# A change to a kernel

A Trainium2 kernel in Tile for eight cores. Each change is traced through the code before it is run; then its result is given, and at the end why.

## The inputs

From the reference program:

~~~python
kernel_name = 'mk_flamingo_gated_d1_seqx_r2_72094f'
~~~

The reference program's inputs, by name, type and shape, before any split over the cores:

~~~text
x: bfloat16 [8, 512, 512]
ctx_1024: bfloat16 [8, 120, 512]
g_xattn: bfloat16 [1]
g_ffn: bfloat16 [1]
L0_xattn_Wq: bfloat16 [512, 512]
L0_xattn_bq: bfloat16 [512]
L0_xattn_Wk: bfloat16 [512, 512]
L0_xattn_bk: bfloat16 [512]
L0_xattn_Wv: bfloat16 [512, 512]
L0_xattn_bv: bfloat16 [512]
L0_xattn_We: bfloat16 [8, 512, 512]
L0_xattn_be: bfloat16 [8, 512]
L0_xattn_Wo: bfloat16 [512, 512]
L0_xattn_bo: bfloat16 [512]
L0_ffn_w_gate: bfloat16 [512, 8]
L0_ffn_w_expert: bfloat16 [512, 512]
L0_ffn_b_expert: bfloat16 [512]
~~~

## The kernel

This version passes the check below.

~~~python
import concourse.bass as bass
import concourse.tile as tile
from concourse import mybir
from concourse import libnrt
from concourse.libnrt import PhysicalAddress
ALU = mybir.AluOpType
AF = mybir.ActivationFunctionType
AX = mybir.AxisListType
BF = mybir.dt.bfloat16
F32 = mybir.dt.float32
ALL = ("core_a", "core_b", "hbm")
D = 512
NK = 120
H = 16
CAP = 100
EPS = 1e-5
SCALE = 1.0 / (32.0 ** 0.5)
def input_shard_spec():
    return {
        "x": (ALL, None, None),
        "ctx_1024": (ALL, None, None),
        "L0_xattn_We": (None, None, ALL),
    }
def _target(arm, rank):
    lg = arm.logical - arm.logical % 8 + rank
    return PhysicalAddress.from_phys(libnrt.logical_to_physical_core_id(lg, arm.node_id_4))
def _engines(arm, dst):
    fab = libnrt.fabric_of("TRN2")
    return fab.get_dma_mask(arm.pa.rid, int(arm.pa.se_id), dst.rid, int(dst.se_id))
def _split_engines(arm):
    left = list(range(16))
    reach = {}
    for r in range(8):
        m = _engines(arm, _target(arm, r))
        reach[r] = [e for e in range(16) if m >> e & 1]
    masks = {}
    for r in sorted(range(8), key=lambda r: len(reach[r])):
        mine = [e for e in left if e in reach[r]][:2]
        assert len(mine) == 2
        for e in mine:
            left.remove(e)
        masks[r] = (1 << mine[0]) | (1 << mine[1])
    return masks
def _arrivals(arm, rank):
    src = _target(arm, rank)
    m = libnrt.fabric_of("TRN2").get_dma_mask(src.rid, int(src.se_id), arm.pa.rid, int(arm.pa.se_id))
    return bin(m).count("1")
def kernel(tc: tile.TileContext, ins: dict, outs: list) -> None:
    nc = tc.nc
    out = outs[0]
    out_v = out.rearrange("b (j p) d -> p b j d", p=128)
    ET = mybir.EngineType
    PE, ACT, DVE, POOL, SP = nc.tensor, nc.scalar, nc.vector, nc.gpsimd, nc.sync
    GROUPS = [list(range(8))]
    GW = D + 9
    NS = 2 + 3 + 7
    with (
        tc.sbuf_pool(name="const", bufs=1) as cp,
        tc.sbuf_pool(name="rot", bufs=2) as rp,
        tc.psum_pool(name="psE", bufs=4) as psE,
        tc.psum_pool(name="psS", bufs=2) as psS,
        tc.psum_pool(name="psM", bufs=2) as psM,
        tc.manual_schedule(engines={ET.PE, ET.Activation, ET.DVE, ET.Pool, ET.SP}),
    ):
        WG = cp.tile([128, 4, GW], BF, name="WG")
        cnt_all = cp.tile([32, 32], BF, name="cnt_all")
        gath = cp.tile([128, 8, 4, D], BF, name="gath")
        gfin = cp.tile([128, 8, 4, D], BF, name="gfin")
        cc_cm = tc.collective(replica_groups=GROUPS, shared_outs=[WG[:], cnt_all[:], gath[:], gfin[:]], sems=NS)
        cc = cc_cm.__enter__()
        s_wg, s_cnt = cc.sems[0:2]
        s_x1 = cc.sems[2:5]
        s_fin = [None] + list(cc.sems[5:12])
        def T(shape, dt, name):
            return cp.tile(shape, dt, name=name)
        xs = T([128, 4, D], BF, "xs")
        xv = ins["x"].rearrange("b (j p) d -> p (b j) d", p=128)
        def load_w(name, eng):
            t = T([128, 4, D], BF, "sb_" + name)
            eng.dma_start(out=t[:], in_=ins[name].rearrange("(c p) d -> p c d", p=128))
            return t
        SP.dma_start(out=xs[:, 0:2, :], in_=xv[:, 0:2, :])
        SP.dma_start(out=xs[:, 2:4, :], in_=xv[:, 2:4, :])
        Wq = load_w("L0_xattn_Wq", SP)
        Wes = T([128, 8, 4, 64], BF, "Wes")
        SP.dma_start(out=Wes[:], in_=ins["L0_xattn_We"].rearrange("e (p q) d -> p e q d", q=4))
        Wo = load_w("L0_xattn_Wo", SP)
        ctx = T([NK, D], BF, "ctx")
        SP.dma_start(out=ctx[:], in_=ins["ctx_1024"].rearrange("b k d -> (b k) d"))
        Wk = load_w("L0_xattn_Wk", SP)
        Wv = load_w("L0_xattn_Wv", SP)
        bv_bc = T([NK, D], BF, "bv_bc")
        SP.dma_start(out=bv_bc[:], in_=ins["L0_xattn_bv"][:].unsqueeze(0).to_broadcast([NK, D]))
        Wx = load_w("L0_ffn_w_expert", SP)
        gg = T([128, 2], BF, "gg")
        ACT.dma_start(out=gg[:, 0:1], in_=ins["g_xattn"][:].unsqueeze(0).to_broadcast([128, 1]))
        ACT.dma_start(out=gg[:, 1:2], in_=ins["g_ffn"][:].unsqueeze(0).to_broadcast([128, 1]))
        be = T([8, D], BF, "be")
        ACT.dma_start(out=be[:], in_=ins["L0_xattn_be"][:, :])
        bqk = T([12, 128], BF, "bqk")
        ACT.dma_start(out=bqk[0:4, :], in_=ins["L0_xattn_bo"].rearrange("(c p) -> c p", p=128))
        ACT.dma_start(out=bqk[4:8, :], in_=ins["L0_xattn_bq"].rearrange("(c p) -> c p", p=128))
        ACT.dma_start(out=bqk[8:12, :], in_=ins["L0_xattn_bk"].rearrange("(c p) -> c p", p=128))
        ones = T([128, 128], BF, "ones")
        wz = T([128, D], BF, "wz")
        DVE.memset(ones[:], 1.0)
        DVE.memset(wz[:], 0.0)
        ident = T([128, 128], BF, "ident")
        POOL.affine_select(out=ident[:], in_=ones[:], pattern=[[-1, 128]], compare_op=ALU.is_equal,
                           fill=0.0, base=0, channel_multiplier=1)
        Wg9 = T([128, 4, 9], BF, "Wg9")
        POOL.memset(Wg9[:], 1.0 / 512)
        POOL.dma_start(out=Wg9[:, :, 0:8], in_=ins["L0_ffn_w_gate"].rearrange("(c p) e -> p c e", p=128))
        bo_row = T([1, D], BF, "bo_row")
        POOL.dma_start(out=bo_row[:], in_=ins["L0_xattn_bo"][:].unsqueeze(0))
        nhalf = T([128, 4], F32, "nhalf")
        phalf = T([128, 4], F32, "phalf")
        POOL.memset(nhalf[:], -0.5)
        POOL.memset(phalf[:], 0.5)
        nsel = T([128, 4, 128], BF, "nsel")
        nsel0 = T([128, 4, 4], BF, "nsel0")
        neg16 = T([128, 4, 4], BF, "neg16")
        DVE.memset(neg16[:], -1.0)
        POOL.affine_select(out=nsel0[:], in_=neg16[:], pattern=[[-32, 4], [-1, 4]], compare_op=ALU.is_equal,
                           fill=0.0, base=0, channel_multiplier=1)
        nsel1 = T([128, 4], F32, "nsel1")
        KT = T([128, 4, 128], BF, "KT")
        DVE.memset(KT[:], 0.0)
        V = T([NK, H, 33], BF, "V")
        DVE.memset(V[:], 1.0)
        negone = T([128, 128], BF, "negone")
        DVE.memset(negone[:], -1.0)
        L32 = T([128, 32], BF, "L32")
        DVE.memset(L32[:], 0.0)
        DVE.memset(L32[:, 0:1], -1.0)
        eight = T([1, 128], BF, "eight")
        DVE.memset(eight[:], 8.0)
        def keep_warm(n, pool=psM, tag="M"):
            warm = pool.tile([128, D], F32, name="warm", tag=tag)
            for _ in range(n):
                PE.matmul(warm[:], lhsT=ones[:], rhs=wz[:], start=True, stop=True)
        keep_warm(9)
        tg = T([128, 2], F32, "tg")
        ACT.activation(out=tg[:], in_=gg[:], func=AF.Tanh)
        tg8 = T([128, 1], F32, "tg8")
        ACT.mul(tg8[:], tg[:, 0:1], 0.125)
        def transposes(dst, src, evacs, strided=False):
            for half in range(2):
                ps = psE.tile([128, 2, D], BF, name="tp", tag="E")
                for k in range(2):
                    c = half * 2 + k
                    for o in range(4):
                        s = src[:, o, c::4] if strided else src[:, o, c * 128:(c + 1) * 128]
                        PE.transpose(ps[:, k, o * 128:(o + 1) * 128], s, ident[:])
                if evacs[half] is ACT:
                    ACT.copy(dst[:, half * 2:half * 2 + 2, :], ps[:])
                else:
                    evacs[half].tensor_copy(dst[:, half * 2:half * 2 + 2, :], ps[:])
        st1 = T([128, 4, 6], F32, "st1")
        mv1 = T([128, 4, 2], F32, "mv1")
        rs1 = T([128, 4], F32, "rs1")
        xn = T([128, 4, D], BF, "xn")
        for j in range(4):
            DVE.bn_stats(out=st1[:, j, :], in_=xs[:, j, :])
        for j in range(4):
            DVE.bn_aggr(out=mv1[:, j, :], in_=st1[:, j, :])
        DVE.tensor_scalar(out=rs1[:], in0=mv1[:, :, 1], scalar1=EPS, scalar2=None, op0=ALU.add)
        DVE.tensor_reduce(out=nsel1[:].unsqueeze(2), in_=nsel0[:].rearrange("p i c -> p c i"), axis=AX.X, op=ALU.add)
        POOL.tensor_tensor(out=rs1[:], in0=rs1[:], in1=nhalf[:], op=ALU.pow)
        nmx = T([128, 4, 128], BF, "nmx")
        POOL.memset(nmx[:], 0.0)
        POOL.tensor_copy(nsel[:], nsel1[:].unsqueeze(2).to_broadcast([128, 4, 128]))
        Sx = T([128, 4, 128], BF, "Sx")
        POOL.memset(Sx[:], 0.0)
        wgt8 = T([128, 8], F32, "wgt8")
        for e in range(8):
            POOL.memset(wgt8[:, e:e + 1], float(8 - e))
        bemb = T([128, 4, 128], BF, "bemb")
        cvTb = T([128, 4, 128], BF, "cvTb")
        WqT = T([128, 4, D], BF, "WqT")
        transposes(WqT, Wq, [ACT, ACT])
        wem = psS.tile([128, 4, 65], F32, name="wem", tag="S")
        for e in range(8):
            PE.matmul(wem[:, :, 0:64], lhsT=ident[:], rhs=Wes[:, e], start=(e == 0), stop=(e == 7))
        for q in range(4):
            PE.matmul(wem[:, q, 64:65], lhsT=be[:, q::4], rhs=ones[0:8, 0:1], start=True, stop=True)
        Wem = T([128, 4, 65], BF, "Wem")
        for j in range(4):
            DVE.tensor_scalar(out=xn[:, j, :], in0=xs[:, j, :], scalar1=mv1[:, j, 0:1], scalar2=rs1[:, j:j + 1],
                              op0=ALU.subtract, op1=ALU.mult)
        ACT.copy(Wem[:], wem[:])
        bT = psS.tile([128, 12], BF, name="bT", tag="S")
        PE.transpose(bT[:], bqk[:], ident[0:12, 0:12])
        xnT = T([128, 4, D], BF, "xnT")
        transposes(xnT, xn, [ACT, DVE])
        bT_s = T([128, 12], F32, "bT_s")
        DVE.tensor_copy(bT_s[:], bT[:])
        WoT = T([128, 4, D], BF, "WoT")
        transposes(WoT, Wo, [ACT, DVE], strided=True)
        bo_t = T([128, 4], F32, "bo_t")
        DVE.tensor_scalar(out=bo_t[:], in0=bT_s[:, 0:4], scalar1=tg[:, 0:1], scalar2=None, op0=ALU.mult)
        QT = T([128, 4, D], BF, "QT")
        def q_proj(c):
            ps = psM.tile([128, D], F32, name="q_ps", tag="M")
            for dc in range(4):
                PE.matmul(ps[:], lhsT=WqT[:, dc, c * 128:(c + 1) * 128], rhs=xnT[:, dc, :], start=(dc == 0), stop=(dc == 3))
            ACT.activation(out=QT[:, c, :], in_=ps[:], func=AF.Identity, bias=bT_s[:, 4 + c:5 + c], scale=1.0)
        q_proj(0)
        ctxT = T([128, 4, NK], BF, "ctxT")
        cps = psS.tile([128, 4, NK], BF, name="cps", tag="S")
        for c in range(4):
            PE.transpose(cps[:, c, :], ctx[:, c * 128:(c + 1) * 128], ident[0:NK, 0:NK])
        DVE.tensor_copy(ctxT[:], cps[:])
        q_proj(1)
        WkT = T([128, 4, D], BF, "WkT")
        transposes(WkT, Wk, [DVE, DVE])
        q_proj(2)
        k_ps = psS.tile([128, 4, NK], F32, name="k_ps", tag="S")
        for c in range(4):
            for dc in range(4):
                PE.matmul(k_ps[:, c, :], lhsT=WkT[:, dc, c * 128:(c + 1) * 128], rhs=ctxT[:, dc, :],
                          start=(dc == 0), stop=(dc == 3))
        DVE.tensor_tensor(out=KT[:, :, 0:NK], in0=k_ps[:], in1=bT_s[:, 8:12].unsqueeze(2).to_broadcast([128, 4, NK]), op=ALU.add)
        q_proj(3)
        WvT = T([128, 4, D], BF, "WvT")
        transposes(WvT, Wv, [DVE, ACT])
        nmT = T([128, 4, 128], BF, "nmT")
        JS = [slice(j * 128, (j + 1) * 128) for j in range(4)]
        ST, PT, OP, ON, OTs, X1T, YP = {}, {}, {}, {}, {}, {}, {}
        def scores(j, part, pool, tag):
            ss = {i: pool.tile([128, 4, NK], F32, name="s_ps", tag=tag) for i in part}
            for c in range(4):
                for i in part:
                    PE.matmul(ss[i][:, c, :], lhsT=QT[32 * i:32 * i + 32, c, JS[j]], rhs=KT[32 * i:32 * i + 32, c, 0:NK],
                              start=True, stop=True)
            for i in part:
                DVE.tensor_reduce(out=nmx[:, j, 32 * i:32 * i + 4].unsqueeze(2), in_=ss[i][:], axis=AX.X, op=ALU.max)
        def maxT(j):
            ps = psS.tile([128, 128], BF, name="m_ps", tag="S")
            PE.transpose(ps[:], nmx[:, j, :], ident[:])
            ACT.copy(nmT[:, j, :], ps[:])
        def scoresT_a(j):
            st = [psE.tile([128, 4, 128], F32, name="st_ps", tag="E") for _ in range(4)]
            for c in range(4):
                for i in range(4):
                    PE.matmul(st[i][:, c, :], lhsT=KT[32 * i:32 * i + 32, c, :], rhs=QT[32 * i:32 * i + 32, c, JS[j]],
                              start=(c == 0), stop=False)
            maxT(j)
            ST[j] = st
            PT[j] = rp.tile([NK, 4, 4, 128], BF, name="PT")
        def scoresT_b(j):
            for c in range(4):
                for i in range(4):
                    PE.matmul(ST[j][i][:, c, :], lhsT=nsel[32 * i:32 * i + 4, c, :], rhs=nmT[32 * i:32 * i + 4, j, :],
                              start=False, stop=(c == 3))
        def exps(j, i):
            ACT.activation(out=PT[j][:, i], in_=ST[j][i][0:NK], func=AF.Exp, scale=SCALE)
        def attn_out(j):
            on = rp.tile([128, 4, 4, 32], BF, name="On")
            for hh in range(2):
                ps = psM.tile([128, 8, 33], F32, name="o_ps", tag="M")
                for k in range(8):
                    c, i = hh * 2 + k // 4, k % 4
                    PE.matmul(ps[:, k, :], lhsT=PT[j][:, i, c, :], rhs=V[:, 4 * c + i, :], start=True, stop=True)
                rec = rp.tile([128, 8, 1], F32, name="rec")
                DVE.reciprocal(rec[:], ps[:, :, 32:33])
                DVE.tensor_tensor(out=on[:, hh * 2:hh * 2 + 2].rearrange("p c i d -> p (c i) d"), in0=ps[:, :, 0:32],
                                  in1=rec[:].to_broadcast([128, 8, 32]), op=ALU.mult)
            ON[j] = on
        def attn_outT(j):
            ps = psM.tile([128, 4, 128], BF, name="ot_ps", tag="M")
            for c in range(4):
                PE.transpose(ps[:, c, :], ON[j][:, c].rearrange("p i d -> p (i d)"), ident[:])
            ot = rp.tile([128, 4, 128], BF, name="OT")
            ACT.copy(ot[:], ps[:])
            OTs[j] = ot
        x1 = T([128, 4, D], BF, "x1")
        lgr = T([128, 4, 9], F32, "lgr")
        ssq = T([128, 4], F32, "ssq")
        msq = T([128, 4], F32, "msq")
        rs2 = T([128, 4], F32, "rs2")
        ve2 = T([128, 4], F32, "ve2")
        def logits(j):
            ps = psS.tile([128, 9], F32, name="gl_ps", tag="S")
            for c in range(4):
                PE.matmul(ps[:], lhsT=xT[:, c, JS[j]], rhs=Wg9[:, c, :], start=(c == 0), stop=False)
            for c in range(4):
                PE.matmul(ps[:], lhsT=OTs[j][:, c, :], rhs=WG[:, c, D:GW], start=False, stop=(c == 3))
            DVE.tensor_tensor(out=lgr[:, j, :], in0=ps[:], in1=gcs[:, 1, :], op=ALU.add)
            POOL.tensor_copy(Sx[:, j, 0::32], lgr[:, j, 8:9].to_broadcast([128, 4]))
        def x1_mm(j):
            ps = psM.tile([128, D], F32, name="x1_ps", tag="M")
            for c in range(4):
                PE.matmul(ps[:], lhsT=OTs[j][:, c, :], rhs=WG[:, c, 0:D], start=(c == 0), stop=(c == 3))
            return ps
        def x1_add(j, ps):
            DVE.tensor_add(x1[:, j, :], ps[:], xb[:, j, :])
        def x1_sq(j):
            junk = rp.tile([128, D], BF, name="junk")
            ACT.activation(out=junk[:], in_=x1[:, j, :], func=AF.Square, accum_out=ssq[:, j:j + 1])
        def x1_var(j):
            js = slice(j, j + 1)
            POOL.tensor_tensor(out=msq[:, js], in0=lgr[:, j, 8:9], in1=lgr[:, j, 8:9], op=ALU.mult)
            POOL.tensor_scalar(out=ve2[:, js], in0=ssq[:, js], scalar1=1.0 / D, scalar2=EPS, op0=ALU.mult, op1=ALU.add)
            POOL.tensor_tensor(out=ve2[:, js], in0=ve2[:, js], in1=msq[:, js], op=ALU.subtract)
            POOL.tensor_tensor(out=rs2[:, js], in0=ve2[:, js], in1=nhalf[:, 0:1], op=ALU.pow)
            POOL.tensor_tensor(out=Sx[:, j, 1:2], in0=ve2[:, js], in1=phalf[:, 0:1], op=ALU.pow)
        def x1T_mm(j):
            ps = psM.tile([128, 4, 128], BF, name="xt_ps", tag="M")
            t = rp.tile([128, 5, 128], BF, name="x1T")
            for c in range(4):
                PE.transpose(ps[:, c, :], x1[:, j, c * 128:(c + 1) * 128], ident[:])
            X1T[j] = t
            DVE.tensor_copy(t[:, 0:4, :], ps[:])
        def sxT_mm(j, eng):
            ps = psS.tile([128, 128], BF, name="sx_ps", tag="S")
            PE.transpose(ps[:], Sx[:, j, :], ident[:])
            if eng is ACT:
                ACT.copy(X1T[j][:, 4, :], ps[:])
            else:
                DVE.tensor_copy(X1T[j][:, 4, :], ps[:])
        ysb = T([128, 2, D], F32, "ysb")
        lg = T([128, 4, 8], F32, "lg")
        mx = T([128, 4], F32, "mx")
        eq = T([128, 4, 8], F32, "eq")
        mi = T([128, 4], F32, "mi")
        M = T([128, 4, 8], BF, "M")
        def route_first():
            b = [128, 3, 8]
            w8 = wgt8[:].unsqueeze(1).to_broadcast(b)
            DVE.tensor_tensor(out=lg[:, 0:3], in0=lgr[:, 0:3, 8:9].to_broadcast(b),
                              in1=gcs[:, 0, 0:8].unsqueeze(1).to_broadcast(b), op=ALU.mult)
            DVE.tensor_tensor(out=lg[:, 0:3], in0=lg[:, 0:3], in1=lgr[:, 0:3, 0:8], op=ALU.add)
            DVE.tensor_reduce(out=mx[:, 0:3].unsqueeze(2), in_=lg[:, 0:3], axis=AX.X, op=ALU.max)
            DVE.tensor_tensor(out=lg[:, 0:3], in0=lg[:, 0:3], in1=mx[:, 0:3].unsqueeze(2).to_broadcast(b), op=ALU.subtract)
            DVE.scalar_tensor_tensor(out=eq[:, 0:3], in0=lg[:, 0:3], scalar=0.0, in1=w8, op0=ALU.is_equal, op1=ALU.mult)
            DVE.tensor_reduce(out=mi[:, 0:3].unsqueeze(2), in_=eq[:, 0:3], axis=AX.X, op=ALU.max)
            DVE.tensor_tensor(out=M[:, 0:3], in0=mi[:, 0:3].unsqueeze(2).to_broadcast(b), in1=w8, op=ALU.is_equal)
        def route(j):
            js = slice(j, j + 1)
            DVE.scalar_tensor_tensor(out=lg[:, j, :], in0=gcs[:, 0, 0:8], scalar=lgr[:, j, 8:9], in1=lgr[:, j, 0:8],
                                     op0=ALU.mult, op1=ALU.add)
            DVE.tensor_reduce(out=mx[:, js], in_=lg[:, j, :], axis=AX.X, op=ALU.max)
            DVE.scalar_tensor_tensor(out=eq[:, j, :], in0=lg[:, j, :], scalar=mx[:, js], in1=wgt8[:], op0=ALU.is_equal, op1=ALU.mult)
            DVE.tensor_reduce(out=mi[:, js], in_=eq[:, j, :], axis=AX.X, op=ALU.max)
            DVE.tensor_scalar(out=M[:, j, :], in0=wgt8[:], scalar1=mi[:, js], scalar2=None, op0=ALU.is_equal)
        def y_mm(j, chunks):
            if j not in YP:
                YP[j] = psE.tile([128, D], F32, name="y_ps", tag="E")[:]
            for c in chunks:
                rhs = Wx[:, c, :] if c < 4 else R[:]
                PE.matmul(YP[j], lhsT=X1T[j][:, c, :], rhs=rhs, start=(c == 0), stop=(c == 4))
        def y_evac(j):
            ACT.copy(ysb[:, j, :], YP[j])
            YP[j] = ysb[:, j, :]
        scores(0, (0, 1), psS, "S")
        scores(0, (2, 3), psM, "M")
        G = T([64, GW], BF, "G")
        g_ps = psE.tile([64, D], F32, name="g_ps", tag="E")
        for q in range(4):
            PE.matmul(g_ps[:], lhsT=Wem[:, q, 0:64], rhs=WoT[:, q, :], start=(q == 0), stop=(q == 3))
        wc_ps = psE.tile([128, 4, 65], F32, name="wc_ps", tag="E")
        for oc in range(4):
            for q in range(4):
                PE.matmul(wc_ps[:, oc, :], lhsT=WoT[:, q, oc * 128:(oc + 1) * 128], rhs=Wem[:, q, :],
                          start=(q == 0), stop=(q == 3))
        ACT.activation(out=G[:, 0:D], in_=g_ps[:], func=AF.Copy, scale=tg8[0:64])
        WcB = T([128, 4, 64], BF, "WcN")
        ACT.activation(out=WcB[:], in_=wc_ps[:, :, 0:64], func=AF.Copy, scale=tg8[:])
        cvt0 = T([128, 4], F32, "cvt0")
        ACT.activation(out=cvt0[:], in_=wc_ps[:, :, 64], func=AF.Copy, scale=tg8[:])
        cvT = T([128, 4], F32, "cvT")
        POOL.tensor_tensor(out=cvT[:], in0=cvt0[:], in1=bo_t[:], op=ALU.add)
        POOL.tensor_copy(cvTb[:], cvT[:].unsqueeze(2).to_broadcast([128, 4, 128]))
        POOL.tensor_copy(bemb[:], Wem[:, :, 64:65].to_broadcast([128, 4, 128]))
        v_ps = psE.tile([NK, D], F32, name="v_ps", tag="E")
        for dc in range(4):
            PE.matmul(v_ps[:], lhsT=ctxT[:, dc, :], rhs=WvT[:, dc, :], start=(dc == 0), stop=(dc == 3))
        Vf = T([NK, D], F32, "Vf")
        ACT.copy(Vf[:], v_ps[:])
        POOL.tensor_tensor(out=V[:, :, 0:32], in0=Vf[:].rearrange("p (h d) -> p h d", d=32),
                           in1=bv_bc[:].rearrange("p (h d) -> p h d", d=32), op=ALU.add)
        g2 = psE.tile([64, 9], F32, name="g2", tag="E")
        for oc in range(4):
            PE.matmul(g2[:], lhsT=WcB[:, oc, :], rhs=Wg9[:, oc, :], start=(oc == 0), stop=(oc == 3))
        ACT.copy(G[:, D:GW], g2[:])
        for arm in tc.SwitchCoreId([ET.Pool], n=128):
            me = arm.logical % 8
            masks = _split_engines(arm)
            dst = WG[(me % 2) * 64:(me % 2) * 64 + 64, me // 2, :]
            transfers = []
            for r in range(8):
                pa = _target(arm, r)
                transfers.append(bass.RemoteDMATransfer(
                    dma_engine_mask=masks[r], srcs=[G[:]],
                    dsts=[bass.Dst(dst, rid=pa.rid, pnc=pa.pnc, write_sem=s_wg.sem)],
                ))
            cc.remote_dma_fused(transfers)
        cc.wait_inc(s_wg, 16, acquire=[WG[:]])
        scores(1, (0, 1), psS, "S")
        scoresT_a(0)
        cvb = psM.tile([128, D], F32, name="cvb_ps", tag="M")
        for q in range(4):
            PE.matmul(cvb[:], lhsT=bemb[:, q, :], rhs=WoT[:, q, :], start=(q == 0), stop=False)
        PE.matmul(cvb[:], lhsT=eight[:], rhs=bo_row[:], start=False, stop=True)
        scoresT_b(0)
        exps(0, 0)
        exps(0, 1)
        scores(1, (2, 3), psS, "S")
        cv_bc = T([128, D], F32, "cv_bc")
        DVE.tensor_scalar(out=cv_bc[:], in0=cvb[:], scalar1=tg8[:], scalar2=None, op0=ALU.mult)
        xb = T([128, 4, D], F32, "xb")
        for j in range(4):
            POOL.tensor_add(xb[:, j, :], xs[:, j, :], cv_bc[:])
        r_ps = psM.tile([128, D], F32, name="r_ps", tag="M")
        for oc in range(4):
            PE.matmul(r_ps[32 * oc:32 * oc + 32, :], lhsT=L32[:], rhs=Wx[:, oc, :], start=True, stop=True)
        R = T([128, D], BF, "R")
        DVE.tensor_copy(R[:], r_ps[:])
        SP.dma_start(out=R[1:2, :], in_=ins["L0_ffn_b_expert"][:].unsqueeze(0))
        gc = psM.tile([128, 2, 9], F32, name="gc_ps", tag="M")
        for oc in range(4):
            PE.matmul(gc[:, 0, :], lhsT=negone[:], rhs=Wg9[:, oc, :], start=(oc == 0), stop=(oc == 3))
        for oc in range(4):
            PE.matmul(gc[:, 1, :], lhsT=cvTb[:, oc, :], rhs=Wg9[:, oc, :], start=(oc == 0), stop=(oc == 3))
        gcs = T([128, 2, 9], F32, "gcs")
        DVE.tensor_copy(gcs[:], gc[:])
        exps(0, 2)
        exps(0, 3)
        xT = T([128, 4, D], BF, "xT")
        def x_transposes(half):
            ps = psM.tile([128, 2, D], BF, name="tp", tag="M")
            for k in range(2):
                c = half * 2 + k
                for o in range(4):
                    PE.transpose(ps[:, k, o * 128:(o + 1) * 128], xs[:, o, c * 128:(c + 1) * 128], ident[:])
            DVE.tensor_copy(xT[:, half * 2:half * 2 + 2, :], ps[:])
        x_transposes(0)
        x_transposes(1)
        def send_x1(h):
            hs = (slice(0, 2), slice(2, 3), slice(3, 4))[h]
            for arm in tc.SwitchCoreId([ET.Pool, ET.SP], n=128):
                me = arm.logical % 8
                if me:
                    pa = _target(arm, 0)
                    cc.remote_dma(gath[:, me, hs, :], x1[:, hs, :], remote_sem=s_x1[h], pid=pa.pnc, routing_id=pa.rid,
                                  dma_engine_mask=_engines(arm, pa))
                else:
                    cc.wait_inc(s_x1[h], sum(_arrivals(arm, r) for r in range(1, 8)), acquire=[gath[:, :, hs, :]])
                    for j in range(hs.start, hs.stop):
                        SP.dma_start(out=out_v[:, 1:8, j], in_=gath[:, 1:8, j, :])
        for k in range(4):
            last = k == 3
            if not last:
                scoresT_a(k + 1)
                if k:
                    x1T_mm(k - 1)
                scoresT_b(k + 1)
                exps(k + 1, 0)
                attn_out(k)
            else:
                attn_out(k)
                x1T_mm(k - 1)
                route_first()
            if k + 2 < 4:
                scores(k + 2, (0, 1), psS, "S")
            if not last:
                exps(k + 1, 1)
            if k:
                x1_sq(k - 1)
                x1_var(k - 1)
                y_mm(k - 1, (0, 1))
            attn_outT(k)
            if not last:
                exps(k + 1, 2)
            if k:
                y_mm(k - 1, (2, 3))
            if k + 2 < 4:
                scores(k + 2, (2, 3), psS, "S")
            if not last:
                exps(k + 1, 3)
            if last:
                logits(k)
                route(k)
            xp = x1_mm(k)
            if k:
                sxT_mm(k - 1, DVE)
                y_mm(k - 1, (4,))
            if k in (1, 2):
                y_evac(k - 1)
            x1_add(k, xp)
            if not last:
                logits(k)
            if k == 0:
                tri = T([128, 128], BF, "tri")
                POOL.affine_select(out=tri[:], in_=ones[:], pattern=[[1, 128]], compare_op=ALU.is_ge,
                                   fill=0.0, base=0, channel_multiplier=-1)
                rm_all = T([32, 32], BF, "rm_all")
                POOL.affine_select(out=rm_all[:], in_=ones[0:32, 0:32], pattern=[[1, 32]], compare_op=ALU.is_gt,
                                   fill=0.0, base=0, channel_multiplier=-1)
                pid = POOL.partition_id()
                rmask = T([32, 4, 128], BF, "rmask")
                POOL.tensor_copy(rmask[:], rm_all[:, bass.ds(pid * 4, 4)].unsqueeze(2).to_broadcast([32, 4, 128]))
                sel4 = T([128, 4, 4], BF, "sel4")
                POOL.memset(sel4[:], 0.0)
                for j in range(4):
                    POOL.memset(sel4[:, j, j:j + 1], 1.0)
                cnt = T([4, 32], BF, "cnt")
                POOL.memset(cnt[:], 0.0)
                rgrp = T([32, 8], BF, "rgrp")
                rgr1 = T([32, 8], BF, "rgr1")
                POOL.affine_select(out=rgr1[:], in_=ones[0:32, 0:8], pattern=[[-4, 8]], compare_op=ALU.is_ge,
                                   fill=0.0, base=0, channel_multiplier=1)
                POOL.affine_select(out=rgrp[:], in_=rgr1[:], pattern=[[4, 8]], compare_op=ALU.is_ge,
                                   fill=0.0, base=3, channel_multiplier=-1)
            if k == 1:
                send_x1(0)
            if k == 2:
                send_x1(1)
        cnp = psS.tile([4, 8], F32, name="cnt_ps", tag="S")
        for j in range(4):
            PE.matmul(cnp[:], lhsT=sel4[:, j, :], rhs=M[:, j, :], start=(j == 0), stop=(j == 3))
        DVE.tensor_copy(cnt[:, 0:8], cnp[:])
        inc = cc.remote_dma_broadcast_einops(cnt_all[:], cnt[:], remote_sem=s_cnt, repeat="R p f -> S (R p) f")
        cc.wait_inc(s_cnt, inc, acquire=[cnt_all[:]])
        loc = psS.tile([128, 4, 8], F32, name="loc_ps", tag="S")
        PE.matmul(loc[:].rearrange("p a b -> p (a b)"), lhsT=tri[:], rhs=M[:].rearrange("p a b -> p (a b)"), start=True, stop=False)
        x1_sq(3)
        x1_var(3)
        x1T_mm(3)
        ex = T([128, 4, 8], F32, "ex")
        se = T([128, 4], F32, "se")
        gs = T([128, 4], F32, "gs")
        Mg = T([128, 4, 8], F32, "Mg")
        DVE.tensor_scalar(out=lg[:, 3, :], in0=lg[:, 3, :], scalar1=mx[:, 3:4], scalar2=None, op0=ALU.subtract)
        for j in range(4):
            ACT.activation(out=ex[:, j, :], in_=lg[:, j, :], func=AF.Exp, scale=rs2[:, j:j + 1], accum_out=se[:, j:j + 1])
        DVE.reciprocal(gs[:], se[:])
        DVE.scalar_tensor_tensor(out=gs[:], in0=gs[:], scalar=tg[:, 1:2], in1=rs2[:], op0=ALU.mult, op1=ALU.mult)
        DVE.tensor_tensor(out=Mg[:], in0=M[:], in1=gs[:].unsqueeze(2).to_broadcast([128, 4, 8]), op=ALU.mult)
        y_mm(3, (0, 1, 2, 3))
        sxT_mm(3, ACT)
        send_x1(2)
        for j in range(4):
            PE.matmul(loc[:, j, :], lhsT=rmask[:, j, :], rhs=cnt_all[:, 0:8], start=False, stop=(j == 3))
        prev = psS.tile([32, 8], F32, name="prev_ps", tag="S")
        PE.matmul(prev[:], lhsT=rm_all[:], rhs=cnt_all[:, 0:8], start=True, stop=True)
        y_mm(3, (4,))
        kp = T([128, 4, 8], F32, "kp")
        DVE.scalar_tensor_tensor(out=kp[:], in0=loc[:], scalar=float(CAP), in1=Mg[:], op0=ALU.is_le, op1=ALU.mult)
        room = T([32, 8], F32, "room")
        DVE.scalar_tensor_tensor(out=room[:], in0=prev[:], scalar=float(CAP), in1=cnt_all[:, 0:8], op0=ALU.is_lt, op1=ALU.mult)
        kk = T([128, 4], F32, "kk")
        DVE.tensor_reduce(out=kk[:].unsqueeze(2), in_=kp[:], axis=AX.X, op=ALU.add)
        rany = T([32, 1], BF, "rany")
        with nc.allow_low_precision("only zero or not matters"):
            DVE.tensor_reduce(out=rany[:], in_=room[:], axis=AX.X, op=ALU.max)
        fps = psS.tile([1, 8], F32, name="flag_ps", tag="S")
        PE.matmul(fps[:], lhsT=rany[:], rhs=rgrp[:], start=True, stop=True)
        fin = T([128, 4, D], BF, "fin")
        def final(eng, j):
            eng.scalar_tensor_tensor(out=fin[:, j, :], in0=YP[j], scalar=kk[:, j:j + 1], in1=x1[:, j, :],
                                     op0=ALU.mult, op1=ALU.add)
        ft = T([128, 2, D], BF, "ft")
        for j in range(2):
            ACT.activation(out=ft[:, j, :], in_=YP[j], func=AF.Copy, scale=kk[:, j:j + 1])
        POOL.tensor_tensor(out=fin[:, 0, :], in0=ft[:, 0, :], in1=x1[:, 0, :], op=ALU.add)
        final(DVE, 2)
        flags = T([1, 8], mybir.dt.int32, "flags")
        DVE.tensor_scalar(out=flags[:], in0=fps[:], scalar1=0.5, scalar2=None, op0=ALU.is_gt)
        final(DVE, 3)
        DVE.tensor_tensor(out=fin[:, 1, :], in0=ft[:, 1, :], in1=x1[:, 1, :], op=ALU.add)
        for arm in tc.SwitchCoreId([ET.Pool, ET.SP], n=128):
            me = arm.logical % 8
            if me:
                pa = _target(arm, 0)
                flag = nc.values_load(flags[0:1, me:me + 1], engines=[ET.Pool], min_val=0, max_val=1)
                with tc.If(flag > 0):
                    for js in (slice(2, 3), slice(3, 4), slice(0, 2)):
                        cc.remote_dma(gfin[:, me, js, :], fin[:, js, :], remote_sem=s_fin[me], pid=pa.pnc,
                                      routing_id=pa.rid, dma_engine_mask=_engines(arm, pa))
            else:
                SP.dma_start(out=out_v[:, 0], in_=fin[:])
                for r in range(1, 8):
                    flag = nc.values_load(flags[0:1, r:r + 1], engines=[ET.SP, ET.Pool], min_val=0, max_val=1)
                    with tc.If(flag > 0):
                        cc.wait_inc(s_fin[r], 3 * _arrivals(arm, r), acquire=[gfin[:, r, :, :]])
                        SP.dma_start(out=out_v[:, r], in_=gfin[:, r, :, :])
        cc_cm.__exit__(None, None, None)
~~~

## The check

Each version is built for the chip and then run in the instruction-level simulator with its race detector on. The run must end, and the outputs must be finite and agree with the reference within bounds. A version can fail by a data race, a semaphore race, a deadlock, NaN or inf, wrong values, a read of memory that it has not written, or a refusal by the build. The simulator fills memory that was never written with NaN and refuses most reads of bytes that still belong to an earlier tile. Tile gives a tile its slot at its first write; tiles of one tag take their slots in the order in which the code first writes them, while other ready work may be reordered; a deadlock over slots is found when the kernel is built. The race detector takes semaphore waits and drains, with what follows from them, as order. Queue order serves between TensorE's matmuls and transposes, except in the row-tile case below; on another engine it does not order a compute instruction's write after an earlier compute instruction's read, whatever the distance. It also counts as data races, when nothing orders them, two engines on one PSUM bank and 32-partition quadrant, reads included; two matmuls from different row tiles of one tiling mode into one bank and quadrant; and two Pool instructions in which different Q7 cores both read or both write the same 16 partitions, the cores being counted from each operand's start partition. A wait on an engine's compute instruction covers its earlier compute instructions. Most reads of SBUF or PSUM bytes last written under another tensor's name are refused, padding included.

## Change 1, to the kernel above

~~~diff
--- before.py
+++ after.py
@@ -53,7 +53,7 @@
     PE, ACT, DVE, POOL, SP = nc.tensor, nc.scalar, nc.vector, nc.gpsimd, nc.sync
     GROUPS = [list(range(8))]
     GW = D + 9
-    NS = 2 + 3 + 7
+    NS = 2 + 4 + 7
     with (
         tc.sbuf_pool(name="const", bufs=1) as cp,
         tc.sbuf_pool(name="rot", bufs=2) as rp,
@@ -69,8 +69,8 @@
         cc_cm = tc.collective(replica_groups=GROUPS, shared_outs=[WG[:], cnt_all[:], gath[:], gfin[:]], sems=NS)
         cc = cc_cm.__enter__()
         s_wg, s_cnt = cc.sems[0:2]
-        s_x1 = cc.sems[2:5]
-        s_fin = [None] + list(cc.sems[5:12])
+        s_x1 = cc.sems[2:6]
+        s_fin = [None] + list(cc.sems[6:13])
         def T(shape, dt, name):
             return cp.tile(shape, dt, name=name)
         xs = T([128, 4, D], BF, "xs")
@@ -139,11 +139,9 @@
             warm = pool.tile([128, D], F32, name="warm", tag=tag)
             for _ in range(n):
                 PE.matmul(warm[:], lhsT=ones[:], rhs=wz[:], start=True, stop=True)
-        keep_warm(9)
-        tg = T([128, 2], F32, "tg")
-        ACT.activation(out=tg[:], in_=gg[:], func=AF.Tanh)
-        tg8 = T([128, 1], F32, "tg8")
-        ACT.mul(tg8[:], tg[:, 0:1], 0.125)
+        keep_warm(5)
+        xT = T([128, 4, D], BF, "xT")
+        WqT = T([128, 4, D], BF, "WqT")
         def transposes(dst, src, evacs, strided=False):
             for half in range(2):
                 ps = psE.tile([128, 2, D], BF, name="tp", tag="E")
@@ -156,6 +154,11 @@
                     ACT.copy(dst[:, half * 2:half * 2 + 2, :], ps[:])
                 else:
                     evacs[half].tensor_copy(dst[:, half * 2:half * 2 + 2, :], ps[:])
+        transposes(xT, xs, [ACT, ACT])
+        tg = T([128, 2], F32, "tg")
+        ACT.activation(out=tg[:], in_=gg[:], func=AF.Tanh)
+        tg8 = T([128, 1], F32, "tg8")
+        ACT.mul(tg8[:], tg[:, 0:1], 0.125)
         st1 = T([128, 4, 6], F32, "st1")
         mv1 = T([128, 4, 2], F32, "mv1")
         rs1 = T([128, 4], F32, "rs1")
@@ -177,8 +180,7 @@
             POOL.memset(wgt8[:, e:e + 1], float(8 - e))
         bemb = T([128, 4, 128], BF, "bemb")
         cvTb = T([128, 4, 128], BF, "cvTb")
-        WqT = T([128, 4, D], BF, "WqT")
-        transposes(WqT, Wq, [ACT, ACT])
+        transposes(WqT, Wq, [ACT, DVE])
         wem = psS.tile([128, 4, 65], F32, name="wem", tag="S")
         for e in range(8):
             PE.matmul(wem[:, :, 0:64], lhsT=ident[:], rhs=Wes[:, e], start=(e == 0), stop=(e == 7))
@@ -189,6 +191,7 @@
             DVE.tensor_scalar(out=xn[:, j, :], in0=xs[:, j, :], scalar1=mv1[:, j, 0:1], scalar2=rs1[:, j:j + 1],
                               op0=ALU.subtract, op1=ALU.mult)
         ACT.copy(Wem[:], wem[:])
+        POOL.tensor_copy(bemb[:], Wem[:, :, 64:65].to_broadcast([128, 4, 128]))
         bT = psS.tile([128, 12], BF, name="bT", tag="S")
         PE.transpose(bT[:], bqk[:], ident[0:12, 0:12])
         xnT = T([128, 4, D], BF, "xnT")
@@ -221,6 +224,12 @@
                 PE.matmul(k_ps[:, c, :], lhsT=WkT[:, dc, c * 128:(c + 1) * 128], rhs=ctxT[:, dc, :],
                           start=(dc == 0), stop=(dc == 3))
         DVE.tensor_tensor(out=KT[:, :, 0:NK], in0=k_ps[:], in1=bT_s[:, 8:12].unsqueeze(2).to_broadcast([128, 4, NK]), op=ALU.add)
+        r_ps = psM.tile([128, D], F32, name="r_ps", tag="M")
+        for oc in range(4):
+            PE.matmul(r_ps[32 * oc:32 * oc + 32, :], lhsT=L32[:], rhs=Wx[:, oc, :], start=True, stop=True)
+        R = T([128, D], BF, "R")
+        ACT.copy(R[:], r_ps[:])
+        SP.dma_start(out=R[1:2, :], in_=ins["L0_ffn_b_expert"][:].unsqueeze(0))
         q_proj(3)
         WvT = T([128, 4, D], BF, "WvT")
         transposes(WvT, Wv, [DVE, ACT])
@@ -245,7 +254,6 @@
                 for i in range(4):
                     PE.matmul(st[i][:, c, :], lhsT=KT[32 * i:32 * i + 32, c, :], rhs=QT[32 * i:32 * i + 32, c, JS[j]],
                               start=(c == 0), stop=False)
-            maxT(j)
             ST[j] = st
             PT[j] = rp.tile([NK, 4, 4, 128], BF, name="PT")
         def scoresT_b(j):
@@ -255,23 +263,26 @@
                               start=False, stop=(c == 3))
         def exps(j, i):
             ACT.activation(out=PT[j][:, i], in_=ST[j][i][0:NK], func=AF.Exp, scale=SCALE)
-        def attn_out(j):
-            on = rp.tile([128, 4, 4, 32], BF, name="On")
-            for hh in range(2):
-                ps = psM.tile([128, 8, 33], F32, name="o_ps", tag="M")
-                for k in range(8):
-                    c, i = hh * 2 + k // 4, k % 4
-                    PE.matmul(ps[:, k, :], lhsT=PT[j][:, i, c, :], rhs=V[:, 4 * c + i, :], start=True, stop=True)
-                rec = rp.tile([128, 8, 1], F32, name="rec")
-                DVE.reciprocal(rec[:], ps[:, :, 32:33])
-                DVE.tensor_tensor(out=on[:, hh * 2:hh * 2 + 2].rearrange("p c i d -> p (c i) d"), in0=ps[:, :, 0:32],
-                                  in1=rec[:].to_broadcast([128, 8, 32]), op=ALU.mult)
-            ON[j] = on
+        def attn_out_half(j, hh):
+            if hh == 0:
+                ON[j] = rp.tile([128, 4, 4, 32], BF, name="On")
+                OP[j] = [None, None]
+            ps = psM.tile([128, 8, 33], F32, name="o_ps", tag="M")
+            OP[j][hh] = ps
+            for k in range(8):
+                c, i = hh * 2 + k // 4, k % 4
+                PE.matmul(ps[:, k, :], lhsT=PT[j][:, i, c, :], rhs=V[:, 4 * c + i, :], start=True, stop=True)
+        def norm(j, hh):
+            ps = OP[j][hh]
+            rec = rp.tile([128, 8, 1], F32, name="rec")
+            DVE.reciprocal(rec[:], ps[:, :, 32:33])
+            DVE.tensor_tensor(out=ON[j][:, hh * 2:hh * 2 + 2].rearrange("p c i d -> p (c i) d"), in0=ps[:, :, 0:32],
+                              in1=rec[:].to_broadcast([128, 8, 32]), op=ALU.mult)
         def attn_outT(j):
             ps = psM.tile([128, 4, 128], BF, name="ot_ps", tag="M")
             for c in range(4):
                 PE.transpose(ps[:, c, :], ON[j][:, c].rearrange("p i d -> p (i d)"), ident[:])
-            ot = rp.tile([128, 4, 128], BF, name="OT")
+            ot = T([128, 4, 128], BF, "OT%d" % j)
             ACT.copy(ot[:], ps[:])
             OTs[j] = ot
         x1 = T([128, 4, D], BF, "x1")
@@ -307,7 +318,7 @@
             POOL.tensor_tensor(out=Sx[:, j, 1:2], in0=ve2[:, js], in1=phalf[:, 0:1], op=ALU.pow)
         def x1T_mm(j):
             ps = psM.tile([128, 4, 128], BF, name="xt_ps", tag="M")
-            t = rp.tile([128, 5, 128], BF, name="x1T")
+            t = T([128, 5, 128], BF, "x1T%d" % j)
             for c in range(4):
                 PE.transpose(ps[:, c, :], x1[:, j, c * 128:(c + 1) * 128], ident[:])
             X1T[j] = t
@@ -372,7 +383,6 @@
         cvT = T([128, 4], F32, "cvT")
         POOL.tensor_tensor(out=cvT[:], in0=cvt0[:], in1=bo_t[:], op=ALU.add)
         POOL.tensor_copy(cvTb[:], cvT[:].unsqueeze(2).to_broadcast([128, 4, 128]))
-        POOL.tensor_copy(bemb[:], Wem[:, :, 64:65].to_broadcast([128, 4, 128]))
         v_ps = psE.tile([NK, D], F32, name="v_ps", tag="E")
         for dc in range(4):
             PE.matmul(v_ps[:], lhsT=ctxT[:, dc, :], rhs=WvT[:, dc, :], start=(dc == 0), stop=(dc == 3))
@@ -380,7 +390,8 @@
         ACT.copy(Vf[:], v_ps[:])
         POOL.tensor_tensor(out=V[:, :, 0:32], in0=Vf[:].rearrange("p (h d) -> p h d", d=32),
                            in1=bv_bc[:].rearrange("p (h d) -> p h d", d=32), op=ALU.add)
-        g2 = psE.tile([64, 9], F32, name="g2", tag="E")
+        maxT(0)
+        g2 = psM.tile([64, 9], F32, name="g2", tag="M")
         for oc in range(4):
             PE.matmul(g2[:], lhsT=WcB[:, oc, :], rhs=Wg9[:, oc, :], start=(oc == 0), stop=(oc == 3))
         ACT.copy(G[:, D:GW], g2[:])
@@ -399,46 +410,31 @@
         cc.wait_inc(s_wg, 16, acquire=[WG[:]])
         scores(1, (0, 1), psS, "S")
         scoresT_a(0)
+        scoresT_b(0)
+        exps(0, 0)
+        exps(0, 1)
         cvb = psM.tile([128, D], F32, name="cvb_ps", tag="M")
         for q in range(4):
             PE.matmul(cvb[:], lhsT=bemb[:, q, :], rhs=WoT[:, q, :], start=(q == 0), stop=False)
         PE.matmul(cvb[:], lhsT=eight[:], rhs=bo_row[:], start=False, stop=True)
-        scoresT_b(0)
-        exps(0, 0)
-        exps(0, 1)
         scores(1, (2, 3), psS, "S")
+        exps(0, 2)
+        exps(0, 3)
         cv_bc = T([128, D], F32, "cv_bc")
-        DVE.tensor_scalar(out=cv_bc[:], in0=cvb[:], scalar1=tg8[:], scalar2=None, op0=ALU.mult)
+        ACT.activation(out=cv_bc[:], in_=cvb[:], func=AF.Copy, scale=tg8[:])
         xb = T([128, 4, D], F32, "xb")
         for j in range(4):
             POOL.tensor_add(xb[:, j, :], xs[:, j, :], cv_bc[:])
-        r_ps = psM.tile([128, D], F32, name="r_ps", tag="M")
-        for oc in range(4):
-            PE.matmul(r_ps[32 * oc:32 * oc + 32, :], lhsT=L32[:], rhs=Wx[:, oc, :], start=True, stop=True)
-        R = T([128, D], BF, "R")
-        DVE.tensor_copy(R[:], r_ps[:])
-        SP.dma_start(out=R[1:2, :], in_=ins["L0_ffn_b_expert"][:].unsqueeze(0))
         gc = psM.tile([128, 2, 9], F32, name="gc_ps", tag="M")
         for oc in range(4):
             PE.matmul(gc[:, 0, :], lhsT=negone[:], rhs=Wg9[:, oc, :], start=(oc == 0), stop=(oc == 3))
         for oc in range(4):
             PE.matmul(gc[:, 1, :], lhsT=cvTb[:, oc, :], rhs=Wg9[:, oc, :], start=(oc == 0), stop=(oc == 3))
         gcs = T([128, 2, 9], F32, "gcs")
-        DVE.tensor_copy(gcs[:], gc[:])
-        exps(0, 2)
-        exps(0, 3)
-        xT = T([128, 4, D], BF, "xT")
-        def x_transposes(half):
-            ps = psM.tile([128, 2, D], BF, name="tp", tag="M")
-            for k in range(2):
-                c = half * 2 + k
-                for o in range(4):
-                    PE.transpose(ps[:, k, o * 128:(o + 1) * 128], xs[:, o, c * 128:(c + 1) * 128], ident[:])
-            DVE.tensor_copy(xT[:, half * 2:half * 2 + 2, :], ps[:])
-        x_transposes(0)
-        x_transposes(1)
+        ACT.copy(gcs[:], gc[:])
+        keep_warm(3)
         def send_x1(h):
-            hs = (slice(0, 2), slice(2, 3), slice(3, 4))[h]
+            hs = slice(h, h + 1)
             for arm in tc.SwitchCoreId([ET.Pool, ET.SP], n=128):
                 me = arm.logical % 8
                 if me:
@@ -453,43 +449,51 @@
             last = k == 3
             if not last:
                 scoresT_a(k + 1)
-                if k:
-                    x1T_mm(k - 1)
+                maxT(k + 1)
+            attn_out_half(k, 0)
+            attn_out_half(k, 1)
+            if not last:
                 scoresT_b(k + 1)
+            if k >= 2:
+                x1_sq(k - 2)
+                x1_var(k - 2)
+            if not last:
                 exps(k + 1, 0)
-                attn_out(k)
-            else:
-                attn_out(k)
-                x1T_mm(k - 1)
-                route_first()
+                exps(k + 1, 1)
+            norm(k, 0)
+            if k >= 2:
+                x1T_mm(k - 2)
+            norm(k, 1)
             if k + 2 < 4:
                 scores(k + 2, (0, 1), psS, "S")
-            if not last:
-                exps(k + 1, 1)
-            if k:
-                x1_sq(k - 1)
-                x1_var(k - 1)
-                y_mm(k - 1, (0, 1))
+            if k >= 2:
+                y_mm(k - 2, (0, 1))
+            else:
+                keep_warm(2, psE, "E")
             attn_outT(k)
             if not last:
                 exps(k + 1, 2)
-            if k:
-                y_mm(k - 1, (2, 3))
+                exps(k + 1, 3)
+            if last:
+                route_first()
+            if k >= 2:
+                y_mm(k - 2, (2, 3))
+            else:
+                keep_warm(2, psE, "E")
             if k + 2 < 4:
                 scores(k + 2, (2, 3), psS, "S")
-            if not last:
-                exps(k + 1, 3)
+            if k >= 2:
+                sxT_mm(k - 2, DVE)
+                y_mm(k - 2, (4,))
+                y_evac(k - 2)
             if last:
                 logits(k)
                 route(k)
-            xp = x1_mm(k)
-            if k:
-                sxT_mm(k - 1, DVE)
-                y_mm(k - 1, (4,))
-            if k in (1, 2):
-                y_evac(k - 1)
-            x1_add(k, xp)
-            if not last:
+            elif k:
+                x1_add(k - 1, x1_mm(k - 1))
+                logits(k)
+            else:
+                keep_warm(3)
                 logits(k)
             if k == 0:
                 tri = T([128, 128], BF, "tri")
@@ -520,14 +524,22 @@
         cnp = psS.tile([4, 8], F32, name="cnt_ps", tag="S")
         for j in range(4):
             PE.matmul(cnp[:], lhsT=sel4[:, j, :], rhs=M[:, j, :], start=(j == 0), stop=(j == 3))
-        DVE.tensor_copy(cnt[:, 0:8], cnp[:])
+        ACT.copy(cnt[:, 0:8], cnp[:])
         inc = cc.remote_dma_broadcast_einops(cnt_all[:], cnt[:], remote_sem=s_cnt, repeat="R p f -> S (R p) f")
         cc.wait_inc(s_cnt, inc, acquire=[cnt_all[:]])
         loc = psS.tile([128, 4, 8], F32, name="loc_ps", tag="S")
         PE.matmul(loc[:].rearrange("p a b -> p (a b)"), lhsT=tri[:], rhs=M[:].rearrange("p a b -> p (a b)"), start=True, stop=False)
+        x1_add(2, x1_mm(2))
+        x1_sq(2)
+        x1_var(2)
+        x1_add(3, x1_mm(3))
+        x1T_mm(2)
         x1_sq(3)
         x1_var(3)
+        y_mm(2, (0, 1, 2, 3))
         x1T_mm(3)
+        sxT_mm(2, ACT)
+        y_mm(2, (4,))
         ex = T([128, 4, 8], F32, "ex")
         se = T([128, 4], F32, "se")
         gs = T([128, 4], F32, "gs")
@@ -541,6 +553,7 @@
         y_mm(3, (0, 1, 2, 3))
         sxT_mm(3, ACT)
         send_x1(2)
+        send_x1(3)
         for j in range(4):
             PE.matmul(loc[:, j, :], lhsT=rmask[:, j, :], rhs=cnt_all[:, 0:8], start=False, stop=(j == 3))
         prev = psS.tile([32, 8], F32, name="prev_ps", tag="S")
~~~

### Trace

1. Hunks in order.
 - `NS = 2 + 4 + 7`; `s_x1 = cc.sems[2:6]`; `s_fin` from `cc.sems[6:13]`.
 - `keep_warm(9)` becomes 5; `xT` and `WqT` are created early; `transposes(xT, xs, [ACT, ACT])` is added (tag E) and the tanh lines follow it.
 - The second `WqT` half is evacuated by DVE.
 - `bemb` moves up to just after `Wem`.
 - `r_ps` (tag M), `R` and its bias DMA move up; the copy is now ACT.
 - `maxT` leaves `scoresT_a`.
 - `attn_out` splits into `attn_out_half` and `norm`, with `OP[j]` holding two M tiles.
 - `OT%d` and `x1T%d` become const tiles.
 - `maxT(0)` goes before `g2`; `g2` goes from tag E to M.
 - `scoresT_b(0)` and the exps are reordered around `cvb`; `cv_bc` and `gcs` are evacuated by ACT; `x_transposes` is removed; `keep_warm(3)` is added.
 - `send_x1` uses `slice(h, h + 1)`, four calls.
 - In the loop, x1, square, transpose and y work moves one iteration later, with warm matmuls in tag E or M.
 - The tail handles j=2 and j=3, with `cnt` copied by ACT.

2. Semaphores. Two plus four plus seven is 13. `sems[6:13]` holds seven, so `s_fin` has indices 0..7, as `s_fin[me]` needs. Each `s_x1[h]`, h=0..3, gets one send per nonzero rank and one wait of `sum(_arrivals(...))`. No semaphore is used twice, so no count can be met by another increment. Slices 0:1, 1:2, 2:3, 3:4 cover `gath` and `out_v[:, 1:8, j]` exactly once.

3. Is each `x1` slice written before it is sent? At k=1, `x1_add(k - 1, x1_mm(k - 1))` writes slice 0, then `send_x1(0)`. At k=2 slice 1 is written, then `send_x1(1)`. At k=3 the `if last` branch writes none. The tail writes slices 2 and 3 before `send_x1(2)` and `send_x1(3)`. Rank 0 blocks on Pool in its waits, but the other ranks need only `WG` (already exchanged) for slices 0 and 1. For the tail sends, rank 0's count broadcast is issued ahead of its waits. No cross-core cycle.

4. Prologue on tag E. `xT` takes two tiles evacuated by ACT, `WqT` two by ACT and DVE. The formula `src[:, o, c * 128:(c + 1) * 128]` into column block `o` of row `c` equals the removed `x_transposes`. `ident` and `xs` are produced earlier by Pool and SP. ACT's `Tanh` now follows the xT copies, and `tg` is first read later, at `bo_t`. DVE reaches the WqT copy after the `nsel1` reduce; it needs only PE transposes, which wait on a DMA. Closed.

5. `bemb`: `POOL.tensor_copy(bemb[:], Wem[:, :, 64:65]...)` reads SBUF written by `ACT.copy(Wem[:], wem[:])` one line above, so Pool never touches PSUM. PE's `wem` needs loads and `ident`, not a later Pool result. All operands start at partition 0, so the Q7 cores keep their own partitions.

6. `R`: `ACT.copy(R[:], r_ps[:])` covers all 128 rows, since the four matmuls write `32 * oc:32 * oc + 32`, K=128 each, one row tile. The SP DMA of row 1 is a tracked write after it. `Wx` and `L32` are earlier. The M slot order is q2, r, q3; ACT drains them in the same order. Closed.

7. `g2` in M. The previous M tiles are the two from `scores(0, (2, 3), psM, "M")`, released by DVE reduces. Then `cvb` takes the other slot, `gc` follows `ACT.copy(G[:, D:GW], g2[:])`, and the warm tile follows the `cv_bc` activation. ACT order is exps(0,0..3), `cv_bc`, `gcs`; PE order is st, cvb, scores(1), gc, warm. Each side waits only on earlier work. `gc` also needs `cvTb` from Pool, issued before the `s_wg` wait. The `Copy` activation with AP scale `tg8[:]` is the form already used for `WcB`, reading PSUM on ACT, which the Trainium skill's PSUM page allows.

8. `maxT(0)` needs all four reduces of `scores(0, ...)`, which precede it, and writes `nmT[:, 0]` before `scoresT_b(0)`. `maxT(k + 1)` in the loop sits before `scoresT_b(k + 1)`; its scores came at k-1 (or in the prologue for k=0). Closed.

9. M slots in the loop. Two `o_ps` tiles are open at once, with bufs=2. The next M tile is `xt_ps` at k>=2, or `ot_ps`. PE order: o0, o1, scoresT_b, xt, ot. DVE order: norm 0, x1T copy, norm 1. `xt_ps` waits for norm(k,0), which needs only o0; norm 1 needs o1, already issued. `ot_ps` then has a slot. At k=0 warm follows ot; at k=1,2 x1_ps follows ot and is drained by `x1_add`. No cycle.

10. E slots. At k=0 the four ST[1] tiles fill the tag; the first `keep_warm(2, psE, "E")` needs `exps(1, 0)`, which ACT runs before the OT copy. The second comes after PE's `attn_outT(0)`, so even a slot from exps(1,2) is reachable. k=1 is alike with ST[2]. At k=2, `y_mm(0, (0, 1))` takes a slot after exps(3,0), and `y_evac(0)` frees it. At k=3 `YP[1]`, then the tail's YP[2] and YP[3], fit four slots.

11. Does a warm matmul clash with a later `scoresT_a` row tile in the same bank? The warm tile has no reader. It uses K=128, the scores K=32, hence different tiling modes; the forbidden pair is two row tiles of one mode. The full-height matmul also occupies every row group that the later one uses, and the TensorE page says matmuls start and complete in program order. `scoresT_a(2)` starts with `start=(c == 0)`, clearing the whole bank's bits, so no warm value is accumulated. This is the least comfortable new access, but closes.

12. `scoresT_b` after `scoresT_a`: row group 32*i writes `ST[j][i]` in both, so each bank keeps one row tile.

13. Late j work. k=2: `x1_sq(0)`, `x1_var(0)` read x1[0] from k=1 and `lgr` from `logits(0)`. `sxT_mm(0)` needs both Sx writes, by Pool earlier. k=3 does j=1. `route_first` reads `lgr[:, 0:3]`, with `logits(2)` done at k=2; `route(3)` follows `logits(3)`.

14. Tail, tag S with two slots: `cnp`, then `loc` held until `kp`. sx(2) uses the cnp slot after `ACT.copy(cnt...)`; sx(3) waits for ACT's sx(2) copy; `prev` waits for sx(3)'s, and `fps` needs `loc` or `prev` drained by kp or room. ACT order is cnt, sq2, sq3, sx2 copy, four Exps, sx3 copy. sq3 needs x1_add(3), whose PE matmul precedes the x1T transposes. Exp needs rs2 for j=0..3, all issued on Pool before `send_x1(2)`. `mx` and `lg` are ready. No cycle.

15. Rotating tiles: `On` for j=2 reuses j=0's slot after `attn_outT(0)`; `PT[k+1]` reuses `PT[k-1]` after its two halves. OT and x1T are const, so `x1_mm(2)` and `x1_mm(3)` still find their own data. The growth is 2 x 1024 plus 2 x 1280 bytes per partition, small.

16. Weighing: no step left a cycle, an unwritten read or an illegal operand. The riskiest new access is the warm tile in tag E, closed by program order and `start=(c == 0)`; next is the two open `o_ps` tiles, closed by norm(k,0) preceding the x1T copy on DVE. The forecast is a pass.

Verdict before the run: it passes the check (chance of passing: 83 in 100).

### Result

The version passed the check.

## Why change 1 passed

A near version read memory that it had not written, or went out of bounds:

~~~text
concourse.bass_interp.WorkerFailure: Worker process crashed during simulation: 1 (exit code 1), 2 (exit code 1), 3 (exit code 1), 4 (exit code 1), 5 (exit code 1), 6 (exit code 1), 7 (exit code 1), 8 (exit code 1)
Worker 1 raised RuntimeError: Attempt to read data for sbuf tensor x1_430 (id: 62) accessed memory that's uninitialized
(The other workers' errors are in this exception's `raised`, and on stderr.)
~~~

From that version to this one:

~~~diff
--- before.py
+++ after.py
@@ -455,7 +455,7 @@
             if not last:
                 scoresT_b(k + 1)
-            if k:
-                x1_sq(k - 1)
-                x1_var(k - 1)
+            if k >= 2:
+                x1_sq(k - 2)
+                x1_var(k - 2)
             if not last:
                 exps(k + 1, 0)
~~~

The easiest place to break is the moved loop work. In this change `x1_add` for slice k-1 runs at the bottom of trip k, for k=1 and k=2: `x1_add(k - 1, x1_mm(k - 1))`. The square, however, sits near the top, and `ACT.activation(out=junk[:], in_=x1[:, j, :], func=AF.Square` reads that same `x1` slice.

The guard `if k >= 2:` with `x1_sq(k - 2)` keeps it right. At k=2 it reads `x1[:, 0, :]`, written at the bottom of k=1; at k=3 it reads slice 1, written at k=2. Slices 2 and 3 are added in the tail before `x1_sq(2)` and `x1_sq(3)`.

The near version had `if k:` and `x1_sq(k - 1)`. At k=1 that reads slice 0 before `x1_add` has written it, and at k=2 slice 1. Its message, "Attempt to read data for sbuf tensor x1_430", names the `x1` tensor. The message gives no slice, but the square at k=1 is the first reader of `x1` in the code, and the readers other than the squares, such as `x1T_mm(k - 2)`, come after the `x1_add` of their slice.

The deciding rule comes from the check and the message: a read such as this square's, of memory that the version has not written, is refused. The order of write and read comes from the code.

The trace in hindsight. The forecast was right. Step 13 decided it: `x1_sq(0)` reads "x1[0] from k=1", and k=3 does j=1.

Step 3 is false in "Rank 0 blocks on Pool in its waits": by default `cc.wait_inc` executes nothing and holds no engine. Rank 0's later accesses to the acquired `gath` slice wait, here `SP.dma_start(out=out_v[:, 1:8, j]`.

Step 4 is false in "`tg` is first read later, at `bo_t`": the first reader is `ACT.mul(tg8[:], tg[:, 0:1], 0.125)`, right after the `Tanh` and on the same engine.

The pass settles, for the simulator, the slot orders of steps 7, 9, 10 and 14 and the warm-tile doubt of step 11. Chip behaviour is not run.

To carry over. When a software pipeline delays a producer such as `x1_add` by an iteration, recompute for the first trips which slice each consumer reads, and check that its write already stands earlier in the code.
